# A change to a kernel

A Trainium2 kernel in raw Bass. Each change is traced through the code before it is run; then its result is given, and at the end why.

## The inputs

From the reference program:

~~~python
kernel_name = 'mk_conv_preact_d2_conv_nchw512_r2_f55387'
~~~

The reference program's inputs, by name, type and shape:

~~~text
x: float32 [16, 256, 32, 32]
L0_conv_conv_w: float32 [64, 256, 1, 1]
L0_conv_conv_b: float32 [64]
L0_conv_conv_k_w: float32 [1, 2, 1, 1]
L0_conv_conv_k_b: float32 [1]
L0_conv_conv_k2_w: float32 [1, 2, 1, 1]
L0_conv_conv_k2_b: float32 [1]
L0_conv_conv_kernel_w: float32 [25, 1, 1, 1]
L0_conv_conv_kernel_b: float32 [25]
L0_conv_conv_kernel2_w: float32 [9, 1, 1, 1]
L0_conv_conv_kernel2_b: float32 [9]
L0_conv_adap_bias: float32 [64]
L0_conv_atrous_bias: float32 [64]
L0_conv_fuse_w: float32 [256, 128, 1, 1]
L0_conv_fuse_b: float32 [256]
L1_conv_Wq: float32 [256, 256]
L1_conv_Wkv: float32 [512, 256]
L1_conv_Wout_w: float32 [256, 256]
L1_conv_Wout_b: float32 [256]
L1_conv_rel_h: float32 [31, 16]
L1_conv_rel_w: float32 [31, 16]
~~~

## The kernel

This version passes the check below. Parts that the changes do not touch are left out, as marked.

~~~python
from contextlib import ExitStack
import numpy as np
import concourse.bass as bass
from concourse import mybir
F32 = mybir.dt.float32
F32R = mybir.dt.float32r
BF16 = mybir.dt.bfloat16
ALU = mybir.AluOpType
ACT = mybir.ActivationFunctionType
AX = mybir.AxisListType
N, C, H, W = 16, 256, 32, 32
HW = H * W
HALF = HW // 2
NC2 = C // 128
CM = 64
GROUP = 8
EPS = 1e-5
BATCH = 4
ITERS = N // BATCH
PITCH = W + 2
PAIR = (H + 2) * PITCH
PADDED = (H + 4) * PITCH + 2
SPAN = H * PITCH
N1, N2 = 25, 9
SHARED = [5 * a + b for a in (0, 2, 4) for b in (0, 2, 4)]
ALONE = [t for t in range(N1) if t not in SHARED]
TAPS = ALONE + SHARED
# ... lines 28 to 36 stand in the diff
WIN = 16
KEYS = WIN * WIN
IN0, IN1 = 8, 24
def tap_of(q):
    return q if q < NA + N2 else q - N2
def build(nc, x, cw_t, taps, columns, wkv, wout_t, out):
    with ExitStack() as ctx:
        def sb(name, shape, dt=F32):
            return ctx.enter_context(nc.sbuf_tensor(name, shape, dt))
        def pb(name):
            return ctx.enter_context(nc.psum_tensor(name, [128, HW], F32))
        def sem(name):
            return ctx.enter_context(nc.semaphore(name))
        xs = sb("xs", [128, N * NC2 * HW])
        fpad = sb("fpad", [128, 7 * PAIR + 4 * PITCH + 4 + SPAN])
        hl = [sb(f"hl{b}", [128, PADDED + 2], F32R) for b in range(2)]
        wdiag = [sb(f"wdiag{b}", [128, CHMAX * 128], F32R) for b in range(2)]
# ... lines 54 to 60 stand in the diff
        cb, yb = cst[:, 704:705], cst[:, 705:706]
        fb = cst[:, 706:708]
        wb = cst[:, 708:710]
        tm = sb("tm", [128, 2 * (N1 + N2) + 6])
        tapv = tm[:, 0:2 * (N1 + N2)]
        mixv = tm[:, 2 * (N1 + N2):]
        nwb = sb("nwb", [128, NC2])
        mv = sb("mv", [128, N, NC2, 2])
        gm = sb("gm", [128, NC2, N])
# ... lines 70 to 79 stand in the diff
        bst = uv[:, 1536:1536 + 24 * BATCH].rearrange("p (j c h s) -> p j c h s", j=BATCH, c=NC2, h=2)
        gin = yd[0][:, 0:16].rearrange("p (j c s) -> p j c s", j=BATCH, c=NC2)
        gout = yd[0][:, 16:32].rearrange("p (j c s) -> p j c s", j=BATCH, c=NC2)
# ... lines 83 to 96 stand in the diff
        s_cw = sem("conv_w_loaded")
        s_x = [sem(f"x_loaded{n}") for n in range(N)]
        s_dve = sem("dve_step")
        s_pool = sem("pool_step")
        s_zero = sem("pads_zeroed")
        s_gin = sem("channel_stats_ready")
        s_gout = sem("group_stats_done")
        s_var = sem("variance_ready")
        s_rstd = sem("rstd_ready")
        s_gmr = sem("shift_ready")
        s_pbias = sem("shift_product_done")
        s_wsc = sem("scaled_weights_ready")
        s_fbias = sem("f_bias_ready")
        s_fmm = sem("f_products_done")
        s_fev = sem("f_stored")
        s_gmm = sem("g_product_done")
# ... lines 113 to 118 stand in the diff
        s_pass = sem("chunk_passed")
        s_uev, s_vev = sem("u_stored"), sem("v_stored")
        s_yd = sem("d_sums_ready")
        s_fuse = sem("fuse_half_done")
# ... lines 123 to 132 stand in the diff
            return xs[:, bass.ds((n * NC2 + c) * HW + h * HALF, HALF)]
        def shifted(tile, base, off, parts=slice(0, 128), rows=slice(0, H)):
            full = tile[parts, bass.ds(base + off + rows.start * PITCH, (rows.stop - rows.start) * PITCH)]
            return full.rearrange("p (r c) -> p r c", c=PITCH)[:, :, 0:W]
        def image(ap):
            return ap.rearrange("p (r c) -> p r c", c=W)
        INTERIOR = 2 * PITCH + 2
        LO, HI = slice(0, 64), slice(64, 128)
        x_v = x.rearrange("n (c p) h w -> p (n c) (h w)", p=128)
        out_v = out.rearrange("n (c p) h w -> p (n c) (h w)", p=128)
        block = ctx.enter_context(nc.Block())
        @block.sync
        def _(sp):
# ... lines 146 to 169 stand in the diff
            steps = [0]
            def link(ins):
                steps[0] += 1
                ins.then_inc(s_pool, 1)
# ... lines 174 to 183 stand in the diff
                for m in range(2):
                    link(pool.tensor_tensor(
                        gk[:, m::2, t0:t1], tapv[:, t0:t1].unsqueeze(1).to_broadcast([128, ITERS, t1 - t0]),
                        s12[:, k, 2 + m::4].unsqueeze(2).to_broadcast([128, ITERS, t1 - t0]), ALU.mult))
# ... lines 188 to 201 left out
            def diagonals(i, m, k, fresh=False):
                j = m * NCH + k
                q0, n = CHUNKS[k]
                if not fresh:
                    pool.wait_ge(s_pass, START + i * (2 * NCH) + (j - 1))
                vals = gw[:, bass.ds((i * 2 + m) * (2 * PASSES) + 2 * q0, 2 * n)]
                pool.tensor_tensor(wdiag[j % 2][:, 0:n * 128].rearrange("p (q m) -> p q m", m=CM),
                                   eye.unsqueeze(1).to_broadcast([128, 2 * n, CM]),
                                   vals.unsqueeze(2).to_broadcast([128, 2 * n, CM]), ALU.mult).then_inc(s_diag, 1)
            def adds(i, s, j):
                for u in range(4):
# ... lines 213 to 239 stand in the diff
            act.dma_start(cw, cw_t.rearrange("(c p) m -> p c m", p=128)).then_inc(s_cw, 16)
            act.dma_start(tm[:, :], taps.to_broadcast([128, 2 * (N1 + N2) + 6])).then_inc(s_const, 16)
# ... lines 242 to 249 stand in the diff
                    act.wait_ge(s_fbias, 2 * (k + 1))
                    bias = fbias[:, 2 * (k % 2) + p:2 * (k % 2) + p + 1]
                    act.activation(shifted(fpad, pr * PAIR, INTERIOR), image(src[:, :]), ACT.Relu,
                                   bias=bias).then_inc(s_fev, 1)
            def hi_a(i, first=False):
                if not first:
                    act.wait_ge(s_pass, START + i * (2 * NCH) - NCH)
                act.activation(hl[0][LO, 0:PADDED], fpad[LO, bass.ds((i + ITERS) * PAIR, PADDED)],
                               ACT.Copy).then_inc(s_hi, 1)
            def hi_b(i, first=False):
                if not first:
                    act.wait_ge(s_pass, START + i * (2 * NCH))
                for parts in (HI, LO):
                    act.activation(hl[1][parts, 0:PADDED], fpad[HI, bass.ds((i + ITERS) * PAIR, PADDED)],
                                   ACT.Copy).then_inc(s_hi, 1)
            def store_u(i, m):
                act.wait_ge(s_pass, START + i * (2 * NCH) + (m * NCH + UCH))
                act.activation(uv[:, 0:HW], pu[:, :], ACT.Copy).then_inc(s_uev, 1)
# ... lines 268 to 322 stand in the diff
            def link(ins):
                steps[0] += 1
# ... lines 325 to 338 stand in the diff
                link(dve.tensor_copy(yd[0][:, 16:32], pf[:, 0:16]))
                link(dve.tensor_tensor(vareps, gout[:, :, :, 0], gout[:, :, :, 0], ALU.mult))
                link(dve.tensor_tensor(vareps, gout[:, :, :, 1], vareps, ALU.subtract))
                dve.tensor_scalar(vareps, vareps, EPS, None, ALU.add).then_inc(s_var, 1)
            def scale(k):
                dve.wait_ge(s_rstd, k + 1)
# ... lines 345 to 355 left out
            def f_bias(k):
                dve.wait_ge(s_pbias, k + 1)
                if k >= 2:
                    dve.wait_ge(s_fev, 2 * (k - 1))
                f = fbias[:, 2 * (k % 2):2 * (k % 2) + 2]
                for parts, first in ((LO, 0), (HI, 1)):
# ... lines 362 to 387 stand in the diff
                t0, t1 = (0, N1) if kk == 0 else (N1, N1 + N2)
# ... lines 389 to 396 stand in the diff
            gd3 = gd[:, :].rearrange("p (i t) -> p i t", i=ITERS)
            for kk in range(2):
                t0, t1 = (0, N1) if kk == 0 else (N1, N1 + N2)
# ... lines 400 to 419 stand in the diff
                    ins.then_inc(s_dve, 1)
# ... lines 421 to 453 stand in the diff
                tap2(N2 - 1, HI, image(yd[1][HI, :])).then_inc(s_yd, 1)
# ... lines 455 to 507 stand in the diff
            pe.sem_inc(s_fuse, START)
            pe.wait_ge(s_const, 32)
            pe.wait_ge(s_cw, 16)
            def groups(k):
                pe.wait_ge(s_gin, k + 1)
                pe.matmul(pf[:, 0:16], gmat, yd[0][:, 0:16], start=True, stop=True).then_inc(s_gout, 1)
            def f_batch(k):
                pe.wait_ge(s_gmr, k + 1)
                for c in range(NC2):
                    mm = pe.matmul(pf[:, HALF:HALF + 4], cw[:, c, :], gmr[:, c, :], start=(c == 0), stop=(c == NC2 - 1))
                mm.then_inc(s_pbias, 1)
# ... lines 519 to 527 stand in the diff
                for p, dst in enumerate((pu, pv)):
                    if k >= 1:
                        pe.wait_ge(s_fev, 2 * (k - 1) + p + 1)
                    for h in range(2):
                        for c in range(NC2):
                            for m, parts in enumerate((LO, HI)):
                                j = 2 * p + m
                                at = ((k * BATCH + j) * NC2 + c) * HW + h * HALF
                                mm = pe.matmul(dst[parts, h * HALF:(h + 1) * HALF], wsc[k % 2][:, c, j, :],
                                               xs[:, at:at + HALF], start=(c == 0), stop=(c == NC2 - 1))
# ... lines 538 to 545 stand in the diff
                    pe.wait_ge(s_diag, i * (2 * NCH) + (j + 1))
                    if q0 == 0:
# ... lines 548 to 553 stand in the diff
                        for h in range(2):
                            rhs = shifted(hl[m], 0, OFFSET[tap_of(q)], rows=slice(16 * h, 16 * h + 16))
                            mm = pe.matmul(dst[:, h * HALF:(h + 1) * HALF], lhs, rhs,
                                           start=(q in (0, NA)), stop=(q in (NA - 1, PASSES - 1)))
                    mm.then_inc(s_pass, 1)
            def fuse(i, s, operands):
                for u in range(4):
                    pe.wait_ge(s_tmp, START + i * 16 + max(4 * s + u - 1, 0))
                    c, h = u // 2, u % 2
                    for e, (wt, y) in enumerate(operands):
# ... lines 564 to 592 stand in the diff
    a = {k: np.ascontiguousarray(v) for k, v in inputs.items()}
    k1, k2 = a["L0_conv_conv_kernel_w"].reshape(-1)[TAPS], a["L0_conv_conv_kernel2_w"].reshape(-1)
    b1, b2 = a["L0_conv_conv_kernel_b"][TAPS], a["L0_conv_conv_kernel2_b"]
# ... lines 596 to 621 left out
~~~

## The check

Each version is built for the chip and then run in the instruction-level simulator with its race detector on. The run must end, and the outputs must be finite and agree with the reference within bounds. A version can fail by a data race, a semaphore race, a deadlock, NaN or inf, wrong values, a read of memory that it has not written, or a refusal by the build. The simulator fills memory that was never written with NaN and refuses most reads of bytes that still belong to an earlier tile.

## Change 1, to the kernel above

~~~diff
--- before.py
+++ after.py
@@ -28,9 +28,9 @@
 NA = len(ALONE)
 OFFSET = [(t // 5) * PITCH + t % 5 for t in TAPS]
 PASSES = NA + 2 * N2
-CHUNKS = [(0, 4), (4, 4), (8, 4), (12, 4), (16, 5), (21, 5), (26, 4), (30, 4)]
+CHUNKS = [(q, min(4, PASSES - q)) for q in range(0, PASSES, 4)]
 NCH = len(CHUNKS)
-UCH = 4
+UCH = NA // 4
 COLUMNS = 128 + CM + 2 * C + 2 + 2 * NC2
 START = 1
 CHMAX = max(n for _, n in CHUNKS)
@@ -54,7 +54,6 @@
         uv = sb("uv", [128, 2 * HW])
         yd = [sb(f"yd{b}", [128, HW]) for b in range(2)]
         tmp = [sb(f"tmp{b}", [128, HALF]) for b in range(2)]
-        junk = sb("junk", [128, HALF], BF16)
         cst = sb("cst", [128, COLUMNS])
         gmat, eye = cst[:, 0:128], cst[:, 128:192]
         fw, fwu = cst[:, 192:448], cst[:, 448:704]
@@ -70,10 +69,23 @@
         gw = sb("gw", [128, 2 * BATCH * PASSES * 2])
         gd = sb("gd", [128, ITERS * (N1 + N2)])
         gdi = sb("gdi", [128, N1 + N2])
-        acc_s = sb("acc_s", [128, N * NC2 * 2])
-        acc_q = sb("acc_q", [128, N * NC2 * 2])
+        accg = sb("accg", [128, N * NC2 * 2])
+        acc1 = sb("acc1", [128, N * NC2])
         acc_w = sb("acc_w", [128, N * NC2 * 4])
-        sm = sb("sm", [128, 24])
+        mvs = sb("mvs", [128, N * NC2])
+        at = sb("at", [128, NC2 * C])
+        minus_half = sb("minus_half", [128, NC2 * BATCH])
+        eps = sb("eps", [128, 2])
+        free_p = 4 * PAIR + 2 * PITCH + 2
+        junk = [fpad[:, free_p + 512 * b:free_p + 512 * (b + 1)].bitcast(BF16) for b in range(2)]
+        l1 = fpad[:, 2 * PITCH + 2:2 * PITCH + 162]
+        go = l1[:, 0:16].rearrange("p (j c e) -> p j c e", j=BATCH, c=NC2)
+        l1v = l1[:, 16:24].rearrange("p (j c) -> p j c", j=BATCH)
+        l1r = l1[:, 24:32].rearrange("p (j c) -> p j c", j=BATCH)
+        off = l1[:, 32:40].rearrange("p (j c) -> p j c", j=BATCH)
+        cen = l1[:, 40:72].rearrange("p (j c w) -> p j c w", j=BATCH, c=NC2)
+        gnw = l1[:, 72:104].rearrange("p (c j w) -> p c j w", c=NC2, j=BATCH)
+        vec = l1[:, 104:136].rearrange("p (c j w) -> p c j w", c=NC2, j=BATCH)
         cw = uv[:, 0:256].rearrange("p (c m) -> p c m", c=NC2)
         wsc = [uv[:, 512 + 512 * b:1024 + 512 * b].rearrange("p (c j m) -> p c j m", c=NC2, j=BATCH)
                for b in range(2)]
@@ -83,14 +95,17 @@
         vareps = yd[0][:, 32:40].rearrange("p (j c) -> p j c", j=BATCH)
         rstd = yd[0][:, 40:48].rearrange("p (j c) -> p j c", j=BATCH)
         gmr = yd[0][:, 48:56].rearrange("p (c j) -> p c j", c=NC2)
-        minus_half = sb("minus_half", [128, 2 * N])
         fbias = yd[0][:, 96:104]
         gall = yd[0][:, 128:144]
         gbar = yd[0][:, 144:146]
+        sm = yd[0][:, 146:147]
         s12 = yd[0][:, 160:192].rearrange("p (k n) -> p k n", k=2)
         sd = yd[0][:, 192:200].rearrange("p (k i) -> p k i", k=2)
         dt = yd[0][:, 200:234]
         gk = yd[1][:, 0:8 * 34].rearrange("p (n t) -> p n t", n=8)
+        wv = yd[1][:, 0:512]
+        wot = yd[1][:, 512:1024]
+        junkl = [tmp[b][:, :].bitcast(BF16) for b in range(2)]
         gkh = yd[1][:, 512:512 + 8 * 34].rearrange("p (n t) -> p n t", n=8)
         pu, pv, pf, pd = pb("pu"), pb("pv"), pb("pf"), pb("pd")
         s_const = sem("const_loaded")
@@ -113,6 +128,8 @@
         s_s12 = sem("kernel_scales_ready")
         s_gw = sem("kernel_values_ready")
         s_gm = sem("pixel_means_ready")
+        s_gd = sem("d_values_ready")
+        s_fb = sem("fusion_bias_ready")
         s_hi = sem("hi_parts_ready")
         s_hl = sem("hi_lo_ready")
         s_diag = sem("diagonals_ready")
@@ -123,10 +140,18 @@
         s_tmp = sem("fused_half_in_tmp")
         s_add = sem("x1_half_ready")
         s_stat = sem("x1_statistic_done")
+        s_xs = sem("x_sums_ready")
+        s_tap0 = sem("first_taps_done")
+        s_gdi = sem("pair_values_ready")
         s_attw = sem("attention_weights_loaded")
-        s_t = sem("tail_product_done")
-        s_tv = sem("tail_operand_ready")
-        s_tp = sem("tail_rstd_ready")
+        s_atm = sem("attention_product_done")
+        s_at = sem("attention_matrix_ready")
+        s_sums = sem("x1_sums_ready")
+        s_l1g = sem("x1_group_stats_done")
+        s_l1e = sem("attention_part_stored")
+        s_l1 = sem("l1_step")
+        s_gnw = sem("window_means_ready")
+        s_vec = sem("inner_vectors_done")
         s_inner = sem("inner_blocks_added")
         s_store = sem("stored")
         def xh(n, c, h):
@@ -146,24 +171,32 @@
             for n in range(N):
                 sp.dma_start(xs[:, n * NC2 * HW:(n + 1) * NC2 * HW].rearrange("p (c f) -> p c f", c=NC2),
                              x_v[:, n * NC2:(n + 1) * NC2, :]).then_inc(s_x[n], 16)
-            with sp.Fori(0, ITERS) as i:
-                for j in (2, 3, 0, 1):
-                    done = (2, 3, 0, 1).index(j)
-                    sp.wait_ge(s_add, START + (i * BATCH + done + 1) * 4)
-                    src = xs[:, bass.ds((i * BATCH + j) * NC2 * HW, NC2 * HW)]
-                    src = src.rearrange("p (c f) -> p c f", c=NC2)
-                    for r0, r1 in ((0, IN0), (IN1, H)):
-                        sp.dma_start(out_v[:, bass.ds((i * BATCH + j) * NC2, NC2), r0 * W:r1 * W],
-                                     src[:, :, r0 * W:r1 * W]).then_inc(s_store, 16)
-            sp.wait_ge(s_fuse, START + 16 * ITERS)
-            sp.dma_start(yd[0][:, 0:512].rearrange("p (k c) -> p k c", k=2),
+            sp.dma_start(wv.rearrange("p (k c) -> p k c", k=2),
                          wkv[C:2 * C, :].rearrange("(k p) c -> p k c", p=128)).then_inc(s_attw, 16)
-            sp.dma_start(yd[1][:, 0:512].rearrange("p (k o) -> p k o", k=2),
+            sp.dma_start(wot.rearrange("p (k o) -> p k o", k=2),
                          wout_t.rearrange("(k p) o -> p k o", p=128)).then_inc(s_attw, 16)
-            for n in range(N):
-                sp.wait_ge(s_inner, n + 1)
-                src = xs[:, n * NC2 * HW:(n + 1) * NC2 * HW].rearrange("p (c f) -> p c f", c=NC2)
-                sp.dma_start(out_v[:, n * NC2:(n + 1) * NC2, IN0 * W:IN1 * W], src[:, :, IN0 * W:IN1 * W]).then_inc(s_store, 16)
+            def store_rows(n, r0, r1):
+                src = xs[:, bass.ds(n * NC2 * HW, NC2 * HW)].rearrange("p (c f) -> p c f", c=NC2)
+                sp.dma_start(out_v[:, bass.ds(n * NC2, NC2), r0 * W:r1 * W],
+                             src[:, :, r0 * W:r1 * W]).then_inc(s_store, 16)
+            def outer_rows(i, s, j):
+                sp.wait_ge(s_add, START + i * 16 + 4 * (s + 1))
+                store_rows(i * BATCH + j, 0, IN0)
+                store_rows(i * BATCH + j, IN1, H)
+            def batch(i, last):
+                outer_rows(i, 2, 0)
+                outer_rows(i, 3, 1)
+                if not last:
+                    outer_rows(i + 1, 0, 2)
+                    outer_rows(i + 1, 1, 3)
+                for j in range(BATCH):
+                    sp.wait_ge(s_inner, START + i * BATCH + (j + 1))
+                    store_rows(i * BATCH + j, IN0, IN1)
+            outer_rows(0, 0, 2)
+            outer_rows(0, 1, 3)
+            with sp.Fori(0, ITERS - 1) as i:
+                batch(i, False)
+            batch(ITERS - 1, True)
             sp.wait_ge(s_store, 16 * 3 * N)
         @block.gpsimd
         def _(pool):
@@ -174,10 +207,15 @@
                 pool.wait_ge(s_pool, steps[0])
             pool.sem_inc(s_add, START)
             link(pool.memset(minus_half[:, :], -0.5))
+            link(pool.memset(eps[:, :], EPS))
             pool.memset(fpad[:, :], 0.0).then_inc(s_zero, 1)
             for k in range(ITERS):
                 pool.wait_ge(s_var, k + 1)
-                pool.tensor_tensor(yd[0][:, 40:48], yd[0][:, 32:40], minus_half[:, 0:8], ALU.pow).then_inc(s_rstd, 1)
+                pool.tensor_tensor(yd[0][:, 40:48], yd[0][:, 32:40], minus_half[:, :], ALU.pow).then_inc(s_rstd, 1)
+            m3 = mvs[:, :].rearrange("p (n c) -> p n c", c=NC2)
+            pool.wait_ge(s_gm, ITERS)
+            link(pool.tensor_tensor(m3, mv[:, :, :, 0], wb.unsqueeze(1).to_broadcast([128, N, NC2]), ALU.subtract))
+            link(pool.tensor_scalar(mvs[:, :], mvs[:, :], float(HW), None, ALU.mult))
             pool.wait_ge(s_s12, 4)
             for k in range(2):
                 t0, t1 = (0, N1) if k == 0 else (N1, N1 + N2)
@@ -213,27 +251,65 @@
                     pool.wait_ge(s_tmp, START + i * 16 + (4 * s + u + 1))
                     dst = xh(i * BATCH + j, u // 2, u % 2)
                     pool.tensor_tensor(dst, tmp[u % 2][:, :], dst, ALU.add).then_inc(s_add, 1)
-            def iteration(i, last):
-                for k in range(2, NCH):
-                    diagonals(i, 0, k)
-                for k in range(2):
-                    diagonals(i, 1, k)
-                adds(i, 0, 2)
-                for k in range(2, NCH):
-                    diagonals(i, 1, k)
+            def channel_sums(i):
+                pool.wait_ge(s_stat, (i + 1) * (10 * BATCH))
+                sums = accg[:, bass.ds(i * 16, 16)].rearrange("p (n e) -> p n e", e=2)[:, :, 0]
+                half = acc1[:, bass.ds(i * 8, 8)]
+                pool.tensor_tensor(sums, sums, half, ALU.add).then_inc(s_l1, 1)
+                pool.wait_ge(s_l1, i * 7 + 1)
+                pool.tensor_tensor(sums, sums, mvs[:, bass.ds(i * 8, 8)], ALU.add).then_inc(s_sums, 1)
+            def window_means(i):
+                pool.wait_ge(s_l1e, START + i * 2 + 1)
+                steps = (
+                    lambda: pool.tensor_tensor(l1v, go[:, :, :, 0], go[:, :, :, 0], ALU.mult),
+                    lambda: pool.tensor_tensor(l1v, go[:, :, :, 1], l1v, ALU.subtract),
+                    lambda: pool.tensor_tensor(l1[:, 16:24], l1[:, 16:24], eps[:, 0:1].to_broadcast([128, 8]), ALU.add),
+                    lambda: pool.tensor_tensor(l1[:, 24:32], l1[:, 16:24], minus_half[:, :], ALU.pow),
+                    lambda: pool.tensor_tensor(off, go[:, :, :, 0], wb.unsqueeze(1).to_broadcast([128, BATCH, NC2]),
+                                               ALU.add),
+                    lambda: pool.tensor_tensor(
+                        l1[:, 40:72].rearrange("p (n w) -> p n w", w=4),
+                        acc_w[:, bass.ds(i * 32, 32)].rearrange("p (n w) -> p n w", w=4),
+                        l1[:, 32:40].unsqueeze(2).to_broadcast([128, 8, 4]), ALU.subtract))
+                for n, step in enumerate(steps):
+                    step().then_inc(s_l1, 1)
+                    pool.wait_ge(s_l1, i * 7 + (n + 2))
+                pool.tensor_tensor(gnw.rearrange("p c j w -> p j c w"), cen,
+                                   l1r.unsqueeze(3).to_broadcast([128, BATCH, NC2, 4]), ALU.mult).then_inc(s_gnw, 1)
+            def batch(i, last):
                 if not last:
                     for k in range(2):
                         diagonals(i + 1, 0, k)
-                adds(i, 1, 3)
                 adds(i, 2, 0)
                 adds(i, 3, 1)
+                if not last:
+                    for k in range(2, NCH):
+                        diagonals(i + 1, 0, k)
+                    for k in range(2):
+                        diagonals(i + 1, 1, k)
+                    adds(i + 1, 0, 2)
+                    for k in range(2, 4):
+                        diagonals(i + 1, 1, k)
+                channel_sums(i)
+                if not last:
+                    for k in range(4, 6):
+                        diagonals(i + 1, 1, k)
+                window_means(i)
+                if not last:
+                    for k in range(6, NCH):
+                        diagonals(i + 1, 1, k)
+                    adds(i + 1, 1, 3)
+            for k in range(NCH):
+                diagonals(0, 0, k, fresh=(k < 2))
             for k in range(2):
-                diagonals(0, 0, k, fresh=True)
+                diagonals(0, 1, k)
+            adds(0, 0, 2)
+            for k in range(2, NCH):
+                diagonals(0, 1, k)
+            adds(0, 1, 3)
             with pool.Fori(0, ITERS - 1) as i:
-                iteration(i, False)
-            iteration(ITERS - 1, True)
-            pool.wait_ge(s_tv, 2)
-            pool.tensor_tensor(tmp[0][:, 224:256], tmp[0][:, 192:224], minus_half[:, :], ALU.pow).then_inc(s_tp, 1)
+                batch(i, False)
+            batch(ITERS - 1, True)
         @block.scalar
         def _(act):
             act.dma_start(cst[:, :], columns).then_inc(s_const, 16)
@@ -242,8 +318,21 @@
             act.sem_inc(s_uev, START)
             act.sem_inc(s_vev, START)
             act.sem_inc(s_tmp, START)
-            act.wait_ge(s_zero, 1)
-            for k in range(ITERS):
+            act.sem_inc(s_l1e, START)
+            def x_sums(k):
+                n = k * BATCH + 1
+                act.wait_ge(s_x[n], 16)
+                if k:
+                    act.wait_ge(s_gout, k)
+                for c in range(NC2):
+                    src = xs[:, (n * NC2 + c) * HW:(n * NC2 + c + 1) * HW]
+                    for e, (func, scale, dst) in enumerate(((ACT.Copy, 1.0 / HW, mv[:, n, c, 0:1]),
+                                                            (ACT.Square, HW ** -0.5, gin[:, 1, c, 1:2]))):
+                        m = 4 * k + 2 * c + e
+                        if m >= 2:
+                            act.wait_ge(s_xs, m - 1)
+                        act.activation(junkl[m % 2], src, func, scale=scale, accum_out=dst).then_inc(s_xs, 1)
+            def store_f(k):
                 for pr, src in ((k, pu), (ITERS + k, pv)):
                     p = 0 if src is pu else 1
                     act.wait_ge(s_fmm, 2 * k + p + 1)
@@ -268,55 +357,109 @@
             def store_v(i, m):
                 act.wait_ge(s_pass, START + i * (2 * NCH) + (m * NCH + NCH))
                 act.activation(uv[:, HW:2 * HW], pv[:, :], ACT.Copy).then_inc(s_vev, 1)
-            def fused(i, s, j):
+            def fused(i, s, j, beside=None):
                 for u in range(4):
                     v = 4 * s + u
                     act.wait_ge(s_fuse, START + i * 16 + (v + 1))
                     act.wait_ge(s_add, START + i * 16 + max(v - 1, 0))
-                    col = acc_s[:, bass.ds((i * BATCH + j) * 4 + u, 1)]
+                    n = i * BATCH + j
+                    col = accg[:, bass.ds(n * 4 + u, 1)] if u % 2 == 0 else acc1[:, bass.ds(n * 2 + u // 2, 1)]
                     act.activation(tmp[u % 2][:, :], pf[:, (u % 2) * HALF:(u % 2 + 1) * HALF], ACT.Identity,
                                    bias=fb[:, u // 2:u // 2 + 1], accum_out=col).then_inc(s_tmp, 1)
-            def stats(i, s, j):
+                    if beside:
+                        beside(u)
+            def statistic(i, j, piece, number):
+                wait, last_two = number
+                if not last_two:
+                    act.wait_ge(s_stat, wait)
+                n = i * BATCH + j
+                if piece < NC2:
+                    act.activation(junk[piece % 2][:, 0:HW], xs[:, bass.ds((n * NC2 + piece) * HW, HW)], ACT.Square,
+                                   bias=nwb[:, piece:piece + 1],
+                                   accum_out=accg[:, bass.ds(n * 4 + (2 * piece + 1), 1)]).then_inc(s_stat, 1)
+                else:
+                    c, w = (piece - 2) // 4, (piece - 2) % 4
+                    r, q = 4 + 8 * (w // 2), 4 + 8 * (w % 2)
+                    img = image(xs[:, bass.ds((n * NC2 + c) * HW, HW)])
+                    act.activation(junk[piece % 2][:, 0:KEYS].rearrange("p (r c) -> p r c", c=WIN),
+                                   img[:, r:r + WIN, q:q + WIN], ACT.Copy, scale=1.0 / KEYS,
+                                   accum_out=acc_w[:, bass.ds(n * 8 + (4 * c + w), 1)]).then_inc(s_stat, 1)
+            def stats(i, s, j, pieces, done):
                 act.wait_ge(s_add, START + i * 16 + 4 * (s + 1))
-                for u in range(4):
-                    act.activation(junk[:, :], xh(i * BATCH + j, u // 2, u % 2), ACT.Square,
-                                   bias=nwb[:, u // 2:u // 2 + 1],
-                                   accum_out=acc_q[:, bass.ds((i * BATCH + j) * 4 + u, 1)]).then_inc(s_stat, 1)
-                    act.wait_ge(s_stat, i * 48 + (12 * s + u + 1))
-                for c in range(NC2):
-                    img = image(xs[:, bass.ds(((i * BATCH + j) * NC2 + c) * HW, HW)])
-                    for w in range(4):
-                        r, q = 4 + 8 * (w // 2), 4 + 8 * (w % 2)
-                        ins = act.activation(junk[:, 0:KEYS].rearrange("p (r c) -> p r c", c=WIN),
-                                             img[:, r:r + WIN, q:q + WIN], ACT.Copy,
-                                             accum_out=acc_w[:, bass.ds((i * BATCH + j) * 8 + (4 * c + w), 1)])
-                        ins.then_inc(s_stat, 1)
-                        act.wait_ge(s_stat, i * 48 + (12 * s + 4 + 4 * c + w + 1))
-            def image_a(i):
-                store_u(i, 0)
-                store_v(i, 0)
-                fused(i, 0, 2)
-            def iteration(i, last):
+                for p in range(*pieces):
+                    first = isinstance(done, int) and done + p - pieces[0] < 2
+                    statistic(i, j, p, (done + (p - pieces[0] - 1), first))
+            def image_p(i, m, s, j):
+                store_u(i, m)
+                store_v(i, m)
+                fused(i, s, j)
+            def first_tap1(i):
+                act.wait_ge(s_yd, START + i * 4)
+                act.activation(gdi[:, :], gd[:, bass.ds(i * (N1 + N2), N1 + N2)], ACT.Copy).then_inc(s_gdi, 1)
+                act.wait_ge(s_gdi, i + 1)
+                act.activation(image(pd[:, :]), shifted(fpad, i * PAIR, OFFSET[0]), ACT.Copy,
+                               scale=gdi[:, 0:1]).then_inc(s_tap0, 1)
+            def first_tap2(i):
+                act.activation(image(yd[1][:, :]), shifted(fpad, i * PAIR, OFFSET[NA]), ACT.Copy,
+                               scale=gdi[:, N1:N1 + 1]).then_inc(s_tap0, 1)
+            def group_stats(i):
+                act.wait_ge(s_l1g, i + 1)
+                act.activation(l1[:, 0:16], pf[:, HALF:HALF + 16], ACT.Copy, scale=1.0 / HW).then_inc(s_l1e, 1)
+            def inner_vectors(i):
+                act.wait_ge(s_vec, i + 1)
+                act.wait_ge(s_inner, START + i * BATCH)
+                act.activation(l1[:, 104:136], pu[:, 0:32], ACT.Copy).then_inc(s_l1e, 1)
+            def batch(i, last):
+                done = i * 40 + 10
                 if not last:
                     hi_a(i + 1)
-                store_u(i, 1)
-                store_v(i, 1)
-                fused(i, 1, 3)
-                fused(i, 2, 0)
-                fused(i, 3, 1)
-                stats(i, 0, 2)
+                    first_tap1(i + 1)
+                fused(i, 2, 0, lambda u: stats(i, 1, 3, (2 + u, 3 + u), done + u))
+                fused(i, 3, 1, lambda u: stats(i, 1, 3, (6 + u, 7 + u), done + 4 + u))
+                stats(i, 1, 3, (0, 2), done + 8)
+                if not last:
+                    first_tap2(i + 1)
+                stats(i, 2, 0, (0, 10), done + 10)
                 if not last:
                     hi_b(i + 1)
-                    image_a(i + 1)
-                stats(i, 1, 3)
-                stats(i, 2, 0)
-                stats(i, 3, 1)
-            hi_a(0, first=True)
-            hi_b(0, first=True)
-            image_a(0)
+                    store_u(i + 1, 0)
+                    store_v(i + 1, 0)
+                    fused(i + 1, 0, 2, lambda u: stats(i, 3, 1, (2 + 2 * u, 4 + 2 * u), done + 20 + 2 * u))
+                else:
+                    stats(i, 3, 1, (2, 10), done + 20)
+                stats(i, 3, 1, (0, 2), done + 28)
+                if not last:
+                    stats(i + 1, 0, 2, (0, 10), done + 30)
+                    store_u(i + 1, 1)
+                group_stats(i)
+                if not last:
+                    store_v(i + 1, 1)
+                inner_vectors(i)
+                if not last:
+                    fused(i + 1, 1, 3)
+            act.wait_ge(s_zero, 1)
+            x_sums(0)
+            for k in range(1, ITERS):
+                x_sums(k)
+                store_f(k - 1)
+                if k == 2:
+                    hi_a(0, first=True)
+                    hi_b(0, first=True)
+            act.wait_ge(s_atm, 1)
+            act.activation(at[:, :], pd[:, 0:NC2 * C], ACT.Copy).then_inc(s_at, 1)
+            store_f(ITERS - 1)
+            act.wait_ge(s_gd, 1)
+            first_tap1(0)
+            act.wait_ge(s_gw, 6)
+            first_tap2(0)
+            act.wait_ge(s_hl, 2)
+            act.wait_ge(s_fb, 1)
+            image_p(0, 0, 0, 2)
+            stats(0, 0, 2, (0, 10), 0)
+            image_p(0, 1, 1, 3)
             with act.Fori(0, ITERS - 1) as i:
-                iteration(i, False)
-            iteration(ITERS - 1, True)
+                batch(i, False)
+            batch(ITERS - 1, True)
         @block.vector
         def _(dve):
             steps = [0]
@@ -325,14 +468,21 @@
                 ins.then_inc(s_dve, 1)
                 dve.wait_ge(s_dve, steps[0])
             dve.sem_inc(s_yd, START)
-            dve.wait_ge(s_const, 32)
-            link(dve.tensor_scalar(nwb[:, :], wb, -1.0, None, ALU.mult))
-            for b in range(2):
-                dve.memset(hl[b][:, :].bitcast(F32), 0.0)
+            dve.sem_inc(s_inner, START)
+            def lo_a(i):
+                dve.wait_ge(s_hi, i * 3 + 1)
+                dve.tensor_tensor(hl[0][HI, 0:PADDED], fpad[LO, bass.ds((i + ITERS) * PAIR, PADDED)],
+                                  hl[0][LO, 0:PADDED].bitcast(F32), ALU.subtract).then_inc(s_hl, 1)
+            def lo_b(i):
+                dve.wait_ge(s_hi, i * 3 + 3)
+                dve.tensor_tensor(hl[1][HI, 0:PADDED], fpad[HI, bass.ds((i + ITERS) * PAIR, PADDED)],
+                                  hl[1][HI, 0:PADDED].bitcast(F32), ALU.subtract).then_inc(s_hl, 1)
             def group_sums(k):
                 m = mv[:, k * BATCH:(k + 1) * BATCH, :, :]
-                link(dve.tensor_tensor(gin[:, :, :, 1], m[:, :, :, 0], m[:, :, :, 0], ALU.mult))
-                link(dve.tensor_tensor(gin[:, :, :, 1], gin[:, :, :, 1], m[:, :, :, 1], ALU.add))
+                for js in (slice(0, 1), slice(2, 4)):
+                    link(dve.tensor_tensor(gin[:, js, :, 1], m[:, js, :, 0], m[:, js, :, 0], ALU.mult))
+                    link(dve.tensor_tensor(gin[:, js, :, 1], gin[:, js, :, 1], m[:, js, :, 1], ALU.add))
+                dve.wait_ge(s_xs, 4 * (k + 1))
                 dve.tensor_copy(gin[:, :, :, 0], m[:, :, :, 0]).then_inc(s_gin, 1)
             def variance(k):
                 dve.wait_ge(s_gout, k + 1)
@@ -362,26 +512,31 @@
                     dve.tensor_scalar(f[parts, :], pf[parts, HALF + first:HALF + 4:2], -1.0, cb[parts, :],
                                       ALU.mult, ALU.add).then_inc(s_fbias, 1)
             for k in range(ITERS):
-                for j in range(BATCH):
+                for slot, j in enumerate((0, 2, 3)):
                     n = k * BATCH + j
                     dve.wait_ge(s_x[n], 16)
                     for c in range(NC2):
                         for h in range(2):
-                            at = (n * NC2 + c) * HW + h * HALF
-                            ins = dve.bn_stats(bst[:, j, c, h, :], xs[:, at:at + HALF])
+                            base = (n * NC2 + c) * HW + h * HALF
+                            ins = dve.bn_stats(bst[:, j, c, h, :], xs[:, base:base + HALF])
                     link(ins)
                     for c in range(NC2):
                         ins = dve.bn_aggr(mv[:, n, c, :], bst[:, j, c, :, :].rearrange("p h s -> p (h s)"))
                     link(ins)
-                    if k >= 1 and j < 3:
-                        (variance, scale, f_bias)[j](k - 1)
+                    if k >= 1:
+                        (variance, scale, f_bias)[slot](k - 1)
                 group_sums(k)
+                if k == 0:
+                    dve.wait_ge(s_const, 32)
+                    link(dve.tensor_scalar(nwb[:, :], wb, -1.0, None, ALU.mult))
+            lo_a(0)
+            lo_b(0)
             k = ITERS - 1
             variance(k)
             scale(k)
             f_bias(k)
             dve.wait_ge(s_gmm, 1)
-            link(dve.tensor_scalar(gall, pd[:, 0:N], cb, 0.0, ALU.add, ALU.max))
+            link(dve.tensor_scalar(gall, pf[:, 64:64 + N], cb, 0.0, ALU.add, ALU.max))
             link(dve.reduce_sum(gbar[:, 0:1], gall, AX.X))
             for kk in range(2):
                 a, b, c = (mixv[:, 3 * kk + e:3 * kk + e + 1] for e in range(3))
@@ -389,8 +544,8 @@
                 base = N1 + N2
                 link(dve.tensor_scalar(gbar[:, 1:2], gbar[:, 0:1], 1.0 / N, b, ALU.mult, ALU.mult))
                 link(dve.tensor_scalar(s12[:, kk, :], gall, a, gbar[:, 1:2], ALU.mult, ALU.add))
-                link(dve.tensor_tensor(sm[:, 0:1], a, b, ALU.add))
-                link(dve.tensor_scalar(dt[:, t0:t1], tapv[:, base + t0:base + t1], sm[:, 0:1], c, ALU.mult, ALU.add))
+                link(dve.tensor_tensor(sm, a, b, ALU.add))
+                link(dve.tensor_scalar(dt[:, t0:t1], tapv[:, base + t0:base + t1], sm, c, ALU.mult, ALU.add))
                 for parts, first in ((LO, 0), (HI, 1)):
                     dve.tensor_copy(sd[parts, kk, :], s12[parts, kk, first::4]).then_inc(s_s12, 1)
             dve.wait_ge(s_s12, 4)
@@ -400,20 +555,12 @@
                 link(dve.tensor_tensor(gd3[:, :, t0:t1], tapv[:, t0:t1].unsqueeze(1).to_broadcast([128, ITERS, t1 - t0]),
                                        sd[:, kk, :].unsqueeze(2).to_broadcast([128, ITERS, t1 - t0]), ALU.mult))
             link(dve.tensor_tensor(gd3, gd3, dt.unsqueeze(1).to_broadcast([128, ITERS, N1 + N2]), ALU.add))
-            link(dve.tensor_scalar(gd[:, :], gd[:, :], 0.0, None, ALU.max))
+            dve.tensor_scalar(gd[:, :], gd[:, :], 0.0, None, ALU.max).then_inc(s_gd, 1)
             link(dve.tensor_tensor(fb, fb, wb, ALU.add))
-            link(dve.tensor_tensor(fb, pd[:, HALF:HALF + NC2], fb, ALU.add))
+            dve.tensor_tensor(fb, pf[:, 96:96 + NC2], fb, ALU.add).then_inc(s_fb, 1)
             base_steps = steps[0]
-            def lo_a(i):
-                dve.wait_ge(s_hi, i * 3 + 1)
-                dve.tensor_tensor(hl[0][HI, 0:PADDED], fpad[LO, bass.ds((i + ITERS) * PAIR, PADDED)],
-                                  hl[0][LO, 0:PADDED].bitcast(F32), ALU.subtract).then_inc(s_hl, 1)
-            def lo_b(i):
-                dve.wait_ge(s_hi, i * 3 + 3)
-                dve.tensor_tensor(hl[1][HI, 0:PADDED], fpad[HI, bass.ds((i + ITERS) * PAIR, PADDED)],
-                                  hl[1][HI, 0:PADDED].bitcast(F32), ALU.subtract).then_inc(s_hl, 1)
-            PER = 1 + NA + 2 * (N2 - 1)
-            def iteration(i, last):
+            PER = NA - 1 + 2 * (N2 - 1) - 1
+            def taps(i, split_b):
                 n = [0]
                 def chained(ins, back):
                     n[0] += 1
@@ -421,33 +568,26 @@
                     if back is not None:
                         dve.wait_ge(s_dve, i * PER + (base_steps + n[0] - back))
                 base = i * PAIR
-                dve.wait_ge(s_yd, START + i * 4)
-                chained(dve.tensor_copy(gdi[:, :], gd[:, bass.ds(i * (N1 + N2), N1 + N2)]), 0)
+                dve.wait_ge(s_tap0, i * 2 + 1)
                 acc1 = image(pd[:, :])
                 acc2 = image(yd[1][:, :])
                 def tap1(t, parts=slice(0, 128), dst=acc1):
                     f, g = shifted(fpad, base, OFFSET[t], parts), gdi[parts, t:t + 1]
-                    if t == 0:
-                        return dve.tensor_scalar(dst[parts], f, g, None, ALU.mult)
                     return dve.scalar_tensor_tensor(out=dst, in0=f, scalar=g, in1=acc1[parts],
                                                     op0=ALU.mult, op1=ALU.add)
                 def tap2(j, parts=slice(0, 128), dst=acc2):
                     f, g = shifted(fpad, base, OFFSET[NA + j], parts), gdi[parts, N1 + j:N1 + j + 1]
-                    if j == 0:
-                        return dve.tensor_scalar(dst, f, g, None, ALU.mult)
                     return dve.scalar_tensor_tensor(out=dst, in0=f, scalar=g, in1=acc2[parts],
                                                     op0=ALU.mult, op1=ALU.add)
-                for t in range(NA):
+                for t in range(1, NA):
                     chained(tap1(t), 0)
-                    if t == 10:
+                    if t == 10 and split_b:
                         lo_b(i)
-                dve.wait_ge(s_fuse, START + i * 16)
-                dve.wait_ge(s_gw, 6)
+                dve.wait_ge(s_tap0, i * 2 + 2)
                 for j in range(N2 - 1):
-                    chained(tap2(j), 1)
+                    if j:
+                        chained(tap2(j), 1)
                     chained(tap1(NA + j), 1)
-                    if j == 5 and not last:
-                        lo_a(i + 1)
                 assert n[0] == PER
                 dve.wait_ge(s_dve, i * PER + (base_steps + PER))
                 tap2(N2 - 1, LO, image(yd[0][HI, :])).then_inc(s_yd, 1)
@@ -455,53 +595,23 @@
                 tap1(N1 - 1, LO, image(yd[0][LO, :])).then_inc(s_yd, 1)
                 dve.wait_ge(s_yd, START + i * 4 + 1)
                 tap1(N1 - 1, HI, image(yd[1][LO, :])).then_inc(s_yd, 1)
+            def inner_blocks(i):
+                dve.wait_ge(s_l1e, START + i * 2 + 2)
+                for j in range(BATCH):
+                    for c in range(NC2):
+                        img = image(xs[:, bass.ds(((i * BATCH + j) * NC2 + c) * HW, HW)])
+                        for b in range(2):
+                            rows = img[:, IN0 + 8 * b:IN0 + 8 * b + 8, IN0:IN1].rearrange("p r (b c) -> p r b c", b=2)
+                            add = vec[:, c, j, 2 * b:2 * b + 2].unsqueeze(1).unsqueeze(3)
+                            ins = dve.tensor_tensor(rows, rows, add.to_broadcast([128, 8, 2, 8]), ALU.add)
+                    ins.then_inc(s_inner, 1)
             dve.wait_ge(s_fev, 2 * ITERS)
-            lo_a(0)
+            taps(0, False)
             with dve.Fori(0, ITERS - 1) as i:
-                iteration(i, False)
-            iteration(ITERS - 1, True)
-            steps[0] = base_steps + ITERS * PER
-            t = tmp[0]
-            dve.wait_ge(s_stat, 48 * ITERS)
-            gin2 = t[:, 0:64].rearrange("p (n c s) -> p n c s", n=N, c=NC2)
-            s3 = acc_s[:, :].rearrange("p (n c h) -> p n c h", n=N, c=NC2)
-            q3 = acc_q[:, :].rearrange("p (n c h) -> p n c h", n=N, c=NC2)
-            wb3 = wb.unsqueeze(1).to_broadcast([128, N, NC2])
-            for e, a in ((0, s3), (1, q3)):
-                link(dve.tensor_tensor(gin2[:, :, :, e], a[:, :, :, 0], a[:, :, :, 1], ALU.add))
-            link(dve.tensor_scalar(t[:, 0:64], t[:, 0:64], 1.0 / HW, None, ALU.mult))
-            link(dve.tensor_tensor(gin2[:, :, :, 0], gin2[:, :, :, 0], mv[:, :, :, 0], ALU.add))
-            dve.tensor_tensor(gin2[:, :, :, 0], gin2[:, :, :, 0], wb3, ALU.subtract).then_inc(s_tv, 1)
-            dve.wait_ge(s_t, 1)
-            link(dve.tensor_copy(t[:, 64:128], pf[:, 0:64]))
-            go = t[:, 64:128].rearrange("p (n c s) -> p n c s", n=N, c=NC2)
-            ve = t[:, 192:224].rearrange("p (n c) -> p n c", n=N)
-            rs = t[:, 224:256].rearrange("p (n c) -> p n c", n=N)
-            link(dve.tensor_tensor(ve, go[:, :, :, 0], go[:, :, :, 0], ALU.mult))
-            link(dve.tensor_tensor(ve, go[:, :, :, 1], ve, ALU.subtract))
-            dve.tensor_scalar(ve, ve, EPS, None, ALU.add).then_inc(s_tv, 1)
-            w3 = acc_w[:, :].rearrange("p (n c w) -> p n c w", n=N, c=NC2)
-            w2 = acc_w[:, :].rearrange("p (n w) -> p n w", w=4)
-            off = t[:, 256:288]
-            link(dve.tensor_tensor(off.rearrange("p (n c) -> p n c", n=N), go[:, :, :, 0], wb3, ALU.add))
-            link(dve.tensor_scalar(acc_w[:, :], acc_w[:, :], 1.0 / KEYS, None, ALU.mult))
-            link(dve.tensor_tensor(w2, w2, off.unsqueeze(2).to_broadcast([128, 2 * N, 4]), ALU.subtract))
-            dve.wait_ge(s_tp, 1)
-            dve.tensor_tensor(tmp[1][:, 0:128].rearrange("p (c n w) -> p n c w", c=NC2, n=N), w3,
-                              rs.unsqueeze(3).to_broadcast([128, N, NC2, 4]), ALU.mult).then_inc(s_tv, 1)
-            dve.wait_ge(s_t, 2)
-            dve.tensor_copy(uv[:, 0:512], pd[:, 0:512]).then_inc(s_tv, 1)
-            dve.wait_ge(s_t, 3)
-            link(dve.tensor_copy(tmp[1][:, 128:256], pf[:, 0:128]))
-            vec = tmp[1][:, 128:256].rearrange("p (c n w) -> p c n w", c=NC2, n=N)
-            for n in range(N):
-                for c in range(NC2):
-                    img = image(xs[:, (n * NC2 + c) * HW:(n * NC2 + c + 1) * HW])
-                    for b in range(2):
-                        rows = img[:, IN0 + 8 * b:IN0 + 8 * b + 8, IN0:IN1].rearrange("p r (b c) -> p r b c", b=2)
-                        add = vec[:, c, n, 2 * b:2 * b + 2].unsqueeze(1).unsqueeze(3).to_broadcast([128, 8, 2, 8])
-                        ins = dve.tensor_tensor(rows, rows, add, ALU.add)
-                ins.then_inc(s_inner, 1)
+                lo_a(i + 1)
+                taps(i + 1, True)
+                inner_blocks(i)
+            inner_blocks(ITERS - 1)
         @block.tensor
         def _(pe):
             pe.sem_inc(s_pass, START)
@@ -519,9 +629,9 @@
                 if k == ITERS - 1:
                     pe.wait_ge(s_gm, ITERS)
                     for c in range(NC2):
-                        pe.matmul(pd[:, 0:N], cw[:, c, :], gm[:, c, :], start=(c == 0), stop=(c == NC2 - 1))
+                        pe.matmul(pf[:, 64:64 + N], cw[:, c, :], gm[:, c, :], start=(c == 0), stop=(c == NC2 - 1))
                     for c in range(NC2):
-                        mm = pe.matmul(pd[:, HALF + c:HALF + c + 1], fw[:, 128 * c:128 * (c + 1)], yb,
+                        mm = pe.matmul(pf[:, 96 + c:97 + c], fw[:, 128 * c:128 * (c + 1)], yb,
                                        start=True, stop=True)
                     mm.then_inc(s_gmm, 1)
                 pe.wait_ge(s_wsc, k + 1)
@@ -538,8 +648,15 @@
                     mm.then_inc(s_fmm, 1)
             for k in range(ITERS):
                 groups(k)
+                if k == ITERS - 1:
+                    pe.wait_ge(s_attw, 32)
+                    for c in range(NC2):
+                        for e in range(NC2):
+                            mm = pe.matmul(pd[:, C * c:C * (c + 1)], wv[:, C * e + 128 * c:C * e + 128 * (c + 1)],
+                                           wot[:, C * e:C * (e + 1)], start=(e == 0), stop=(e == NC2 - 1))
+                    mm.then_inc(s_atm, 1)
                 f_batch(k)
-            def passes(i, m):
+            def passes(i, m, between=None):
                 pe.wait_ge(s_hl, i * 2 + (m + 1))
                 for k, (q0, n) in enumerate(CHUNKS):
                     j = m * NCH + k
@@ -548,6 +665,8 @@
                         pe.wait_ge(s_uev, START + i * 2 + m)
                     if q0 == NA:
                         pe.wait_ge(s_vev, START + i * 2 + m)
+                        if between:
+                            between()
                     dst = pu if q0 < NA else pv
                     for q in range(q0, q0 + n):
                         lhs = wdiag[j % 2][:, (q - q0) * 128:(q - q0 + 1) * 128]
@@ -564,29 +683,47 @@
                         mm = pe.matmul(pf[:, h * HALF:(h + 1) * HALF], wt[:, 128 * c:128 * (c + 1)],
                                        y[:, h * HALF:(h + 1) * HALF], start=(e == 0), stop=(e == len(operands) - 1))
                     mm.then_inc(s_fuse, 1)
-            with pe.Fori(0, ITERS) as i:
-                for m in range(2):
-                    passes(i, m)
-                    pe.wait_ge(s_uev, START + i * 2 + (m + 1))
-                    pe.wait_ge(s_vev, START + i * 2 + (m + 1))
-                    fuse(i, m, ((fwu, uv[:, 0:HW]), (fw, uv[:, HW:2 * HW])))
+            def group_product(i, units):
+                pe.wait_ge(s_sums, i + 1)
+                pe.wait_ge(s_tmp, START + units)
+                pe.matmul(pf[:, HALF:HALF + 16], gmat, accg[:, bass.ds(i * 16, 16)],
+                          start=True, stop=True).then_inc(s_l1g, 1)
+            def attention(i, us):
+                pe.wait_ge(s_uev, START + us)
+                pe.wait_ge(s_gnw, i + 1)
+                for o in range(NC2):
+                    for c in range(NC2):
+                        mm = pe.matmul(pu[:, 16 * o:16 * (o + 1)], at[:, C * c + 128 * o:C * c + 128 * (o + 1)],
+                                       l1[:, 72 + 16 * c:72 + 16 * (c + 1)], start=(c == 0), stop=(c == NC2 - 1))
+                mm.then_inc(s_vec, 1)
+            def fuse_p(i, m):
+                pe.wait_ge(s_uev, START + i * 2 + (m + 1))
+                pe.wait_ge(s_vev, START + i * 2 + (m + 1))
+                fuse(i, m, ((fwu, uv[:, 0:HW]), (fw, uv[:, HW:2 * HW])))
+            def batch(i, last):
                 pe.wait_ge(s_yd, START + i * 4 + 4)
                 for m in range(2):
                     fuse(i, 2 + m, ((fw, yd[m]),))
-            pe.wait_ge(s_tv, 1)
-            pe.matmul(pf[:, 0:4 * N], gmat, tmp[0][:, 0:4 * N], start=True, stop=True).then_inc(s_t, 1)
-            pe.wait_ge(s_attw, 32)
-            for c in range(NC2):
-                for k in range(NC2):
-                    mm = pe.matmul(pd[:, 256 * c:256 * (c + 1)], yd[0][:, 256 * k + 128 * c:256 * k + 128 * (c + 1)],
-                                   yd[1][:, 256 * k:256 * (k + 1)], start=(k == 0), stop=(k == NC2 - 1))
-            mm.then_inc(s_t, 1)
-            pe.wait_ge(s_tv, 4)
-            for o in range(NC2):
-                for c in range(NC2):
-                    mm = pe.matmul(pf[:, 64 * o:64 * (o + 1)], uv[:, 256 * c + 128 * o:256 * c + 128 * (o + 1)],
-                                   tmp[1][:, 64 * c:64 * (c + 1)], start=(c == 0), stop=(c == NC2 - 1))
-            mm.then_inc(s_t, 1)
+                if not last:
+                    pe.wait_ge(s_l1e, START + i * 2)
+                    passes(i + 1, 0)
+                    fuse_p(i + 1, 0)
+                    passes(i + 1, 1, lambda: group_product(i, i * 16 + 20))
+                else:
+                    group_product(i, 16 * ITERS)
+                attention(i, i * 2 + (2 if last else 4))
+                if not last:
+                    pe.wait_ge(s_l1e, START + i * 2 + 1)
+                    fuse_p(i + 1, 1)
+            pe.wait_ge(s_fev, 2 * ITERS)
+            pe.wait_ge(s_at, 1)
+            pe.wait_ge(s_fb, 1)
+            for m in range(2):
+                passes(0, m)
+                fuse_p(0, m)
+            with pe.Fori(0, ITERS - 1) as i:
+                batch(i, False)
+            batch(ITERS - 1, True)
 def kernel(**inputs):
     import concourse.bacc as bacc
     from concourse.bass_utils import run_bass_kernel_spmd as run
~~~

### Trace

1. Hunks in order.
- Constants: CHUNKS, UCH.
- SBUF: `junk` and `l1` move into `fpad`; `at`, `accg`, `acc1`, `mvs`, `eps` are new; `sm`, `wv`, `wot`, `junkl` alias `yd`/`tmp`.
- Semaphores added; s_t, s_tv, s_tp removed.
- SP: early weight loads into `yd[1]`, per-batch stores.
- Pool: `mvs`, `channel_sums`, `window_means`, new order.
- ACT: `x_sums`, first taps, split statistics, l1 copies.
- DVE: three images per batch, hl memsets removed, taps from 1, `inner_blocks` per batch.
- PE: small products move to `pf` bank 0; `group_product` and `attention` join the loop.

2. Chunks. NA = 16 and PASSES = 34, so CHUNKS is 0,4,...,28 with n=4, then (32,2). NCH = 9, UCH = 4, and q0 = 16 starts chunk 4. With 9 chunks, does `wdiag[j % 2]` still alternate? j runs 0..17 over both m, and 17 (buffer 1) is followed by 0 (buffer 0). `s_pass ... + (j - 1)` covers use j-2.

3. Space, in bytes per partition. xs 131072, fpad 37280, hl 9824, wdiag 4096, uv 8192, yd 8192, tmp 4096, cst 2840, tm 296, nwb 8, mv 256, gm 128, gw 2176, gd 544, gdi 136, accg 256, acc1 128, acc_w 512, mvs 128, at 2048, minus_half 32, eps 8: 212248. The usable space is about 208 KiB. The old total was 212432, so the new one is smaller.

4. Does `junk` hit live f data? It covers 4*PAIR+70 to 4*PAIR+1093. Taps of pair 3 reach offset 140+31*34+31 = 1225, which is 4*PAIR+69. Pair 5 begins at 4*PAIR+1156. Pair 4 itself is read by hi and lo of iteration 0, and `act.wait_ge(s_hl, 2)` precedes the first statistic. `l1` occupies 70..229 of pair 0; its first write, `group_stats(0)`, comes after fused step 2, which needs taps(0) through s_yd. Pair 1 starts at 1156. No overlap in time.

5. The hl memsets are gone, leaving columns 1226 and 1227 unwritten. The largest rhs index is 140+31*34+31 = 1225, because `shifted` keeps 0:W. Those columns are never read.

6. `hi_a(0)` at k == 2 reads pair 4 from store_f(0) on the same engine. Is that read ordered? store_f(1) waits s_fmm 4, whose product follows `pe.wait_ge(s_fev, ...)` of 2. Both store_f(0) writes had completed.

7. `x_sums`. Only j = 1 is taken from DVE; ACT writes mv[n,c,0] and gin[:,1,c,1]. `group_sums` uses js 0:1 and 2:4 for the squares, then waits s_xs 4(k+1) before reading all means. mv[n=1,c,1] is unwritten, and no printed line reads it; the full body of `scale` is left out. WAR with groups(k-1) is closed by `act.wait_ge(s_gout, k)`. junkl reuse waits m-1. Square with scale 1/32 sums to the mean square.

8. `yd[1]` holds wv/wot before gk. The attention product precedes f_batch(3) on PE, matmuls complete in order, and s_gmm leads to s_s12, which Pool waits for before writing gk. `pd[:, 0:512]` is one bank; each 256-column group finishes before the next start. The Trainium skill's PSUM page says a start clears bits and not data, so the first group stays intact.

9. Products in pf 64:80 and 96:98 sit in bank 0. DVE then reads f_bias from bank 1, while variance(3) had left bank 0 before s_gmr 4. fb is read before s_fb, which PE awaits before the passes.

10. First taps. gdi and pd are overwritten after `s_yd, START + i*4`, meaning all four outputs of the previous taps. `first_tap2(i+1)` follows fused(i,3), hence PE's last read of yd[1]. For i = 0, s_gw 6 frees gk. A pointer scale on an ACTIVATE is legal on the Trainium skill's ScalarE page. DVE count: 15 + 8 + 7 = 30 = PER. Tap1 and tap2 alternate with back = 1, so each accumulator's previous write has finished.

11. Statistics. Batch 0 gets 10 up front, then 30 in batch(0), reaching 40 before stats(1,0) adds more. Piece order 2..9,0,1 and then 0.. alternates junk parity. Piece 2 at done = 10 waits 9, which completes everything but the latest use. The accg even columns get halves u = 0 and 2, and acc1 gets u = 1 and 3. Adding HW*(mean-wb), then scaling by 1/HW, matches the old sums.

12. Can the batch loop deadlock? Take i = 0. Pool issues diagonals(1,0,*), then (1,1,0..1), adds(1,0), (1,1,2..3), then channel_sums waits s_stat 40. ACT reaches 40 after fused(1,0), before stats(1,0). Pool then issues diagonals 4 and 5; PE at chunk 4 runs group_product. ACT passes store_u(1,1) at chunk 3 and does group_stats; window_means proceeds, diagonals 6..8 follow, and store_v and attention finish. inner_vectors waits s_inner START+0. DVE's taps(1) needs hi_b(1), which comes earlier on ACT. The circle stays open at i = 2 by the same order. Batch 3 skips the next-image work, calls group_product after s_tmp START+64, and attention waits START+8, all reached.

13. PSUM reuse. group_product waits s_tmp 16i+20, so fused(i+1,0) emptied pf bank 1; fuse_p(i+1,1) waits s_l1e 2i+1. attention waits s_uev 2i+4, which is store_u(i+1,1), before writing pu. The next passes wait s_l1e 2(i+1), after inner_vectors read pu. Does PE overwrite a bank under ACT? These waits say no.

14. l1 hazards. gnw for i is written after s_l1e 2i+1, which in ACT order includes inner_vectors(i-1), after attention(i-1). vec is rewritten after s_inner START+4i. The s_l1 count is 1+6 = 7 per batch, matching i*7. Pool's chain waits after every step, so the Q7 ordering warning is met.

15. Names and stores. PE's `at = ...` is local to f_batch, and DVE's was renamed base. `taps` is shadowed only inside DVE. Stores: 32 outer plus 16 inner = 48, and the final wait is 16*48. Inner stores wait s_inner; outer stores touch rows that inner_blocks does not write. inner_blocks(i) runs after s_l1e 2i+2, hence after every statistic of batch i.

16. No fault was found. The riskiest new access is the scratch carved from `fpad`; `act.wait_ge(s_hl, 2)` and the 69-against-70 boundary close it. Remaining doubt lies in left-out lines and builder rules for Copy with a pointer scale. The forecast is a pass.

Verdict before the run: it passes the check (chance of passing: 80 in 100).

### Result

The version passed the check.

## Why change 1 passed

A near version failed with a data race:

~~~text
RaceCondition: Single-core race (core 0)
READ(fpad) without proper synchronization with prior op WRITE(fpad) which is Activation instruction #230, but this READ is only synchronized with Activation instructions through #226.
Prior Instruction I-1536 : ACT Activation out=[dt.bfloat16@fpad_set+9384:[[18640, 128], [1, 256]], dt.float32@acc_w_set:R[Activation_tmp_1534][[128, 128], [1, 1]]] in=[dt.float32@xs_set:R[Activation_tmp_1528][[32768, 128], [32, 16], [1, 16]], 0, 0.00390625, 0] func=ActivationFunctionType.Copy  update:S[x1_statistic_done]++1
[cut]
~~~

From that version to this one:

~~~diff
--- before.py
+++ after.py
@@ -77,7 +77,7 @@
         minus_half = sb("minus_half", [128, NC2 * BATCH])
         eps = sb("eps", [128, 2])
-        free_p = 4 * PAIR + 2 * PITCH
+        free_p = 4 * PAIR + 2 * PITCH + 2
         junk = [fpad[:, free_p + 512 * b:free_p + 512 * (b + 1)].bitcast(BF16) for b in range(2)]
-        l1 = fpad[:, 2 * PITCH:2 * PITCH + 160]
+        l1 = fpad[:, 2 * PITCH + 2:2 * PITCH + 162]
         go = l1[:, 0:16].rearrange("p (j c e) -> p j c e", j=BATCH, c=NC2)
         l1v = l1[:, 16:24].rearrange("p (j c) -> p j c", j=BATCH)
~~~

The easiest place to break is the `junk` scratch carved out of `fpad`. Pair 3's widest tap starts at 4*34 + 4 = 140 and ends at 140 + 31*34 + 31 = 1225 from the pair's start. With PAIR = 1156 that is 4*PAIR + 69, inside pair 4's left pad columns.

`free_p = 4 * PAIR + 2 * PITCH + 2` starts the scratch at 4*PAIR + 70, one float past that read, and it ends at 4*PAIR + 1093, before pair 5. Pair 4's own readers are finished first by `act.wait_ge(s_hl, 2)`.

The near version dropped the `+ 2`. Its message prints a bfloat16 write at `fpad_set+9384`, which is float 4692 = 4*1156 + 68. Floats 68 and 69 counted from pair 4's start are therefore written by window statistics (`func=ActivationFunctionType.Copy`, `x1_statistic_done`). The message does not name the reader; by the code only a DVE tap on pair 3 reads those floats once the statistics have begun, and the message shows that read ordered behind Activation instructions through #226 but not behind #230. Ordering that read after the write would not have sufficed: by the code those two pads must read as zero (not run).

The rule, from the message, is that a read needs synchronization with the prior write. Disjoint bytes satisfy it here. The matching shift of `l1` is likely not what the message concerns, since its address lies in `junk`.

The trace in hindsight. The forecast was right. Step 4 decided it: it set the last tap float at 4*PAIR+69 against a scratch start at 4*PAIR+70, the same boundary that the near run broke, and step 16 named it as the riskiest access. The totals hold: 212248 and 212432 bytes, PER = 30, 40 statistics per batch, and 48 stores. Step 7 leaned on the left-out body of `scale` for the unwritten `mv[n=1,c,1]`. The pass settles, for this checker, that doubt and the one about Copy with a pointer scale; it settles neither on a chip.

To carry over. When scratch is carved out of a padded buffer whose neighbour is still being read, compute the last element of the neighbour's widest shifted read, pad columns included, and compare it with the first scratch element.
